# A change to a kernel

A Trainium2 kernel in Tile. Each change is traced through the code before it is run; then its result is given, and at the end why.

## The kernel

This version passes the check below.

~~~python
from contextlib import ExitStack
import concourse.bass as bass
import concourse.tile as tile
from concourse import mybir
from concourse.masks import make_identity
from concourse._compat import with_exitstack
FP = mybir.dt.float32
BF = mybir.dt.bfloat16
I32 = mybir.dt.int32
AF = mybir.ActivationFunctionType
ALU = mybir.AluOpType
AX = mybir.AxisListType
PSUM = bass.MemoryType.PSUM
P = 128
LN_EPS = 1e-5
ATT_EPS = 1e-7
RMS_EPS = 1e-5
NEG = -1.0e30
LOW = -3.0e38
ET = mybir.EngineType
@with_exitstack
def kernel_body(
    ctx: ExitStack,
    tc: tile.TileContext,
    x: bass.AP,
    W: bass.AP,
    Wi: bass.AP,
    Wf: bass.AP,
    Wg: bass.AP,
    conv_i: bass.AP,
    conv_f: bass.AP,
    g_norm: bass.AP,
    Wo: bass.AP,
    gate_w: bass.AP,
    expert_bias: bass.AP,
    w1: bass.AP,
    w2: bass.AP,
    w3: bass.AP,
    out: bass.AP,
):
    nc = tc.nc
    B, T, C = x.shape
    NB = T // P
    NH = W.shape[0] - 3 * C
    HS = C // NH
    HV = HS + 1
    NG = NH // 4
    NE, _, HID = w1.shape
    CK = conv_i.shape[1]
    FCH = [(f, min(P, HID - f)) for f in range(0, HID, P)]
    f0l = FCH[-1][0]
    HT = B // 2 * NB
    NS = (2 * HT * P + NE * (P - 1)) // P
    assert T == 4 * P and C == P and HS == 8
    const = ctx.enter_context(tc.tile_pool(name="const", bufs=1))
    resid = ctx.enter_context(tc.tile_pool(name="resid", bufs=B))
    lnp = ctx.enter_context(tc.tile_pool(name="ln", bufs=1))
    rp = ctx.enter_context(tc.tile_pool(name="route", bufs=1))
    ps_r = ctx.enter_context(tc.tile_pool(name="ps_r", bufs=3, space=PSUM))
    ps_1 = ctx.enter_context(tc.tile_pool(name="ps_1", bufs=1, space=PSUM))
    wnat = const.tile([P, 4, C], FP, tag="wnat", name="wnat")
    xs = []
    for b in range(B):
        xb = resid.tile([P, NB, C], FP, tag="x", name=f"x0_{b}")
        nc.sync.dma_start(out=xb, in_=x[b].rearrange("(n p) c -> p n c", p=P))
        xs.append(xb)
        if b == 0:
            nc.sync.dma_start(
                out=wnat[:, 0:3, :], in_=W[0 : 3 * C, :].rearrange("(k p) c -> p k c", p=P)
            )
            nc.sync.dma_start(out=wnat[:NH, 3, :], in_=W[3 * C : 3 * C + NH, :])
    gnat = const.tile([NE, C], FP, tag="gnat", name="gnat")
    bias8 = const.tile([P, NE], FP, tag="bias8", name="bias8")
    w13 = const.tile([P, NE, 2, HID], FP, tag="w13", name="w13")
    w2s = const.tile([P, NE, len(FCH), C], FP, tag="w2s", name="w2s")
    hw = const.tile([P, 4, C], FP, tag="hw", name="hw")
    cw = const.tile([P, 2, CK], FP, tag="cw", name="cw")
    gn = const.tile([P, 1], FP, tag="gn", name="gn")
    zero = const.tile([P, C], FP, tag="zero", name="zero")
    xg = [tc.dram_tile([NS * P, C], FP, name=f"xg_{q}") for q in range(2)]
    yg = [tc.dram_tile([NS * P, C], FP, name=f"yg_{q}") for q in range(2)]
    def later_loads():
        nc.sync.dma_start(out=gnat, in_=gate_w)
        nc.sync.dma_start(out=bias8, in_=expert_bias.partition_broadcast(P))
        nc.sync.dma_start(out=cw[:, 0, :], in_=conv_i)
        nc.sync.dma_start(out=cw[:, 1, :], in_=conv_f)
        nc.sync.dma_start(out=gn, in_=g_norm.unsqueeze(1))
        for k, w in enumerate((Wi, Wf, Wg, Wo)):
            nc.sync.dma_start(out=hw[:, k, :], in_=w)
        nc.sync.dma_start(out=w13[:, :, 0, :], in_=w1.rearrange("e c f -> c e f"))
        nc.sync.dma_start(out=w13[:, :, 1, :], in_=w3.rearrange("e c f -> c e f"))
        for k, (f0, fn) in enumerate(FCH):
            nc.sync.dma_start(
                out=w2s[:fn, :, k, :], in_=w2[:, f0 : f0 + fn, :].rearrange("e f c -> f e c")
            )
    def clear(q):
        nc.sync.dma_start(
            out=xg[q].rearrange("(n p) c -> p n c", p=P),
            in_=zero.unsqueeze(1).to_broadcast([P, NS, C]),
        )
    ident = const.tile([P, P], FP, tag="ident", name="ident")
    make_identity(nc, ident)
    ones = const.tile([P, P], FP, tag="ones", name="ones")
    nc.gpsimd.memset(ones, 1.0)
    upto = const.tile([P, P], FP, tag="upto", name="upto")
    nc.gpsimd.affine_select(
        out=upto, in_=ones, pattern=[[1, P]], compare_op=ALU.is_ge, fill=0.0,
        base=0, channel_multiplier=-1,
    )
    after = const.tile([P, P], FP, tag="after", name="after")
    nc.gpsimd.affine_select(
        out=after, in_=ones, pattern=[[-1, P]], compare_op=ALU.is_gt, fill=0.0,
        base=0, channel_multiplier=1,
    )
    negm = const.tile([P, P], FP, tag="negm", name="negm")
    nc.vector.tensor_scalar(negm, upto, -NEG, NEG, ALU.mult, ALU.add)
    negm4 = const.tile([P, 4, P], BF, tag="negm4", name="negm4")
    nc.vector.tensor_copy(negm4, negm.unsqueeze(1).to_broadcast([P, 4, P]))
    identb = const.tile([P, P], BF, tag="identb", name="identb")
    nc.vector.tensor_copy(identb, ident)
    mhalf = const.tile([P, 1], FP, tag="mhalf", name="mhalf")
    nc.vector.memset(mhalf, -0.5)
    aeps = const.tile([P, 1], FP, tag="aeps", name="aeps")
    nc.vector.memset(aeps, ATT_EPS)
    upto_b = const.tile([P, P], BF, tag="upto_b", name="upto_b")
    nc.vector.tensor_tensor(upto_b, upto, ident, ALU.subtract)
    ones_b = const.tile([P, P], BF, tag="ones_b", name="ones_b")
    nc.gpsimd.memset(ones_b, 1.0)
    kidx = const.tile([P, HT], FP, tag="kidx", name="kidx")
    jidx = const.tile([P, NS], FP, tag="jidx", name="jidx")
    nc.gpsimd.iota(
        kidx, pattern=[[P, HT]], base=0, channel_multiplier=0,
        allow_small_or_imprecise_dtypes=True,
    )
    nc.gpsimd.iota(
        jidx, pattern=[[1, NS]], base=0, channel_multiplier=0,
        allow_small_or_imprecise_dtypes=True,
    )
    nc.gpsimd.memset(w2s[HID - f0l :, :, len(FCH) - 1, :], 0.0)
    nc.gpsimd.memset(zero, 0.0)
    eidx = const.tile([P, NE], FP, tag="eidx", name="eidx")
    for e in range(NE):
        nc.gpsimd.memset(eidx[:, e : e + 1], float(e - NE))
    END = object()
    def ring(nm):
        return ps_r.tile([P, 2, T], FP, tag="r", name=nm)
    def run(stream):
        for _ in stream:
            pass
    def chain(*streams):
        for s in streams:
            yield from s
    def both(*streams):
        streams = list(streams)
        while streams:
            streams = [s for s in streams if next(s, END) is not END]
            yield
    def skip(n):
        for _ in range(n):
            yield
    def normed(xb, dst, nm):
        st = lnp.tile([P, NB, nc.vector.BN_STATS_DIM], FP, tag="st", name=f"st_{nm}", bufs=2)
        mv = lnp.tile([P, NB, nc.vector.BN_AGGR_DIM], FP, tag="mv", name=f"mv_{nm}", bufs=2)
        for n in range(NB):
            nc.vector.bn_stats(st[:, n, :], xb[:, n, :])
        for n in range(NB):
            nc.vector.bn_aggr(mv[:, n, :], st[:, n, :])
        rs = lnp.tile([P, NB], FP, tag="rs", name=f"rs_{nm}", bufs=2)
        nc.gpsimd.tensor_scalar(rs, mv[:, :, 1], LN_EPS, None, ALU.add)
        nc.gpsimd.tensor_tensor(rs, rs, mhalf[:, 0:1].to_broadcast([P, NB]), ALU.pow)
        for n in range(NB):
            nc.vector.tensor_scalar(
                dst[:, n, :], xb[:, n, :], mv[:, n, 0:1], rs[:, n : n + 1],
                ALU.subtract, ALU.mult,
            )
    def turned(dst, xn, nm):
        ps = ring(f"ps_{nm}")[:, 0, :]
        for n in range(NB):
            nc.tensor.transpose(ps[:, n * P : (n + 1) * P], xn[:, n, :], ident)
        nc.scalar.copy(dst, ps)
    gT = const.tile([P, NE], FP, tag="gT", name="gT")
    hsel = const.tile([P, NG], FP, tag="hsel", name="hsel")
    wT = const.tile([P, 4, P], FP, tag="wT", name="wT")
    wfk = const.tile([P, CK, C], FP, tag="wfk", name="wfk")
    def weights():
        pw = ring("pw")
        p4 = pw[:, 0, :].rearrange("p (k c) -> p k c", k=4)
        for k in range(3):
            nc.tensor.transpose(p4[:, k, :], wnat[:, k, :], ident)
        nc.tensor.transpose(p4[:, 3, :NH], wnat[:NH, 3, :], ident[:NH, :NH])
        nc.scalar.copy(wT[:, 0:3, :], p4[:, 0:3, :])
        nc.scalar.copy(wT[:, 3, :NH], p4[:, 3, :NH])
        nc.vector.tensor_reduce(
            hsel, ident.rearrange("p (j g d) -> p g j d", g=NG, d=HS), AX.XY, ALU.add
        )
    def later_weights():
        pw = ring("pw2")
        nc.tensor.transpose(pw[:, 0, 0:NE], gnat, ident[:NE, :NE])
        nc.vector.tensor_copy(gT, pw[:, 0, 0:NE])
        dg = rp.tile([P, CK, C], FP, tag="xn", name="dg")
        nc.gpsimd.tensor_tensor(
            dg, ident.unsqueeze(1).to_broadcast([P, CK, C]),
            cw[:, 1, :].unsqueeze(2).to_broadcast([P, CK, C]), ALU.mult,
        )
        yield
        pc = ring("pc")[:, 0, :]
        nc.tensor.matmul(pc, ones, dg, start=True, stop=True)
        nc.vector.tensor_tensor(
            wfk, pc.rearrange("p (k c) -> p k c", k=CK),
            hw[:, 1, :].unsqueeze(1).to_broadcast([P, CK, C]), ALU.mult,
        )
        yield
    def attention(first_half_done):
        ctx_a = ExitStack()
        ap1 = ctx_a.enter_context(tc.tile_pool(name="a1", bufs=1))
        ap2 = ctx_a.enter_context(tc.tile_pool(name="a2", bufs=2))
        od = ps_1.tile([P, T], FP, tag="od", name="od")
        oo = ps_1.tile([P, T], FP, tag="oo", name="oo")[:, 0 : (NB - 1) * P]
        nc.vector.memset(od, 0.0)
        nc.vector.memset(oo, 0.0)
        gst = []
        for k in range(2):
            gs = ap1.tile([P, 4, T], BF, tag=f"gs{k}", name=f"gs{k}")
            gt = ap1.tile([P, 4, T], BF, tag=f"gt{k}", name=f"gt{k}")
            nc.gpsimd.memset(gs, 1.0)
            nc.gpsimd.memset(gt, -1.0)
            gst.append((gs, gt))
        pairs = [(i, j) for j in range(NB - 1) for i in range(j + 1, NB)]
        NF = NB - 1
        made = {}
        def gates(b):
            xn = ap1.tile([P, NB, C], FP, tag="xn", name=f"xn_a{b}")
            normed(xs[b], xn, f"a{b}")
            yield
            xnT = ap1.tile([P, T], FP, tag="xnT", name=f"xnT_{b}")
            turned(xnT, xn, f"a{b}")
            yield
            pr = ring(f"pr_{b}")
            for n in range(NB):
                cols = slice(n * P, (n + 1) * P)
                nc.tensor.matmul(
                    pr[:, 0, n * NH : (n + 1) * NH], xnT[:, cols], wT[:, 3, :NH],
                    start=True, stop=True,
                )
            for n in range(NB):
                cols = slice(n * P, (n + 1) * P)
                nc.tensor.matmul(pr[:, 1, cols], xnT[:, cols], wT[:, 2, :], start=True, stop=True)
            r = pr[:, 0, 0 : NB * NH]
            lq = ap1.tile([P, NB * NH], FP, tag="lq", name=f"lq_{b}")
            rneg = ap1.tile([P, NB * NH], FP, tag="rneg", name=f"rneg_{b}")
            nc.vector.tensor_scalar(lq, r, 0.0, None, ALU.min)
            nc.vector.scalar_tensor_tensor(rneg, lq, 2.0, r, ALU.mult, ALU.subtract)
            nc.scalar.activation(rneg, rneg, AF.Exp)
            nc.scalar.activation(rneg, rneg, AF.Ln, bias=ones[:, 0:1])
            v = ap2.tile([P, NB, NH, HV], FP, tag="v", name=f"v_{b}", bufs=3)
            nc.gpsimd.memset(v[:, :, :, HS:HV], 1.0)
            nc.scalar.copy(
                v.rearrange("p n h w -> p (n h) w")[:, :, 0:HS],
                pr[:, 1, :].rearrange("p (n h d) -> p (n h) d", n=NB, d=HS),
            )
            yield
            nc.vector.tensor_tensor(lq, lq, rneg, ALU.subtract)
            pp = ring(f"pqk_{b}")
            for w in range(2):
                nc.tensor.matmul(pp[:, w, :], wT[:, w, :], xnT, start=True, stop=True)
            qT = ap2.tile([P, T], FP, tag="qT", name=f"qT_{b}")
            nc.scalar.copy(qT, pp[:, 0, :])
            kf = ap2.tile([P, T], FP, tag="kf", name=f"kf_{b}")
            nc.vector.tensor_copy(kf, pp[:, 1, :])
            yield
            pg = ring(f"pG_{b}")
            n0, n1, n2 = NB * NH, NF * NH, (NF - 1) * NH
            pe = pg[:, 0, 0 : n0 + n1 + n2]
            nc.tensor.matmul(pe[:, 0:n0], upto, lq, start=True, stop=True)
            nc.tensor.matmul(pe[:, n0 : n0 + n1], after, lq[:, 0:n1], start=True, stop=True)
            nc.tensor.matmul(pe[:, n0 + n1 :], ones, lq[:, NH : NH + n2], start=True, stop=True)
            G3 = ap1.tile([P, 3, NB * NH], BF, tag="G3", name=f"G3_{b}")
            rest = ap1.tile([P, NB * NH], FP, tag="rest", name=f"rest_{b}")
            nc.vector.tensor_copy(
                G3[:, 0, :].rearrange("p (g j n) -> p g j n", g=NG, n=NB),
                pe[:, 0:n0].rearrange("p (n j g) -> p g j n", n=NB, g=NG),
            )
            nc.vector.tensor_tensor(
                rest.rearrange("p (g j n) -> p g j n", g=NG, n=NB),
                pe[:, 0:n0].rearrange("p (n j g) -> p g j n", n=NB, g=NG),
                G3[:, 0, :].rearrange("p (g j n) -> p g j n", g=NG, n=NB), ALU.subtract,
            )
            nc.vector.tensor_copy(G3[:, 1, :], rest)
            nc.vector.tensor_tensor(G3[:, 2, :], rest, G3[:, 1, :], ALU.subtract)
            ab = ap2.tile([P, NF * NH + n1 + n2], FP, tag="ab", name=f"ab_{b}")
            nc.scalar.activation(ab, pe[:, NH:], AF.Exp)
            yield
            pt3 = ring(f"pg3_{b}")[0 : NB * NH, 0, 0 : 3 * P].rearrange("p (r t) -> p r t", r=3)
            for k in range(3):
                nc.tensor.matmul(pt3[:, k, :], G3[:, k, :], identb, start=True, stop=True)
            GT = ap1.tile([NB * NH, 3, P], BF, tag="GT", name=f"GT_{b}")
            nc.scalar.copy(GT, pt3)
            gd = tc.dram_tile([NB * NH, 3, P], BF, name=f"gd_{b}")
            nc.sync.dma_start(out=gd, in_=GT)
            gs, gt = gst[b % 2]
            for g in range(NG):
                rows = gd[4 * NB * g : 4 * NB * (g + 1)].rearrange("m r t -> r m t")
                for r0, dst in ((0, gs), (3, gt)):
                    nc.sync.dma_start(
                        out=dst[32 * g + r0 : 32 * g + r0 + 3].rearrange(
                            "p j (n t) -> p (j n) t", t=P
                        ),
                        in_=rows,
                    )
            o = ap2.tile([P, len(pairs), NH, HV], FP, tag="vo", name=f"vo_{b}")
            a3 = ab.rearrange("p (k h) -> p k h", h=NH)
            for k, (i, j) in enumerate(pairs):
                if i == j + 1:
                    src, by = v[:, j, :, :], NF + j
                else:
                    src, by = o[:, k - 1, :, :], 2 * NF + i - 2
                nc.gpsimd.tensor_tensor(
                    o[:, k, :, :], src, a3[:, by, :].unsqueeze(2).to_broadcast([P, NH, HV]),
                    ALU.mult,
                )
            yb = ap2.tile([P, NB, NH, HV], FP, tag="yb", name=f"yb_{b}")
            made[b] = (qT, kf, v, o, a3, yb)
            yield
        def absolute(dst, src):
            nc.vector.tensor_scalar(
                dst.bitcast(I32), src.bitcast(I32), 0x7FFFFFFF, None, ALU.bitwise_and
            )
        ROUND = (
            ((0, 0, 4),),
            ((1, 1, 3), (3, 3, 1)),
            ((2, 2, 2),),
        )
        AT = {(t, 0): (0, t * P) for t in range(NB)}
        AT.update({(1, 1): (1, 0), (2, 1): (1, P), (3, 1): (1, 2 * P), (3, 3): (1, 3 * P)})
        AT.update({(2, 2): (2, 0), (3, 2): (2, P)})
        def keys(b, g):
            kT = ap2.tile([P, T], FP, tag="kT", name=f"kT_{b}_{g}")
            nc.gpsimd.tensor_scalar(kT, made[b][1], hsel[:, g : g + 1], None, ALU.mult)
            return kT
        def decay(b, g, half, dec):
            gs, gt = gst[b % 2]
            pd = ring(f"pd_{b}_{g}_{half}")
            for k in range(2):
                i = 2 * half + k
                nc.tensor.matmul(pd[:, k, :], identb, negm4, start=True, stop=False)
                for hh in range(4):
                    r, t = slice(32 * g, 32 * g + 6), slice(i * P, (i + 1) * P)
                    nc.tensor.matmul(
                        pd[:, k, hh * P : (hh + 1) * P], gs[r, hh, t], gt[r, hh, t],
                        start=False, stop=(hh == 3),
                    )
            nc.scalar.activation(
                dec[:, 2 * half : 2 * half + 2, :, :],
                pd.rearrange("p k (h t) -> p k h t", h=4), AF.Exp,
            )
        def scores(b, g, qT, kT, rnd):
            sp = [ring(f"s_{b}_{g}_{rnd}_{pair}") for pair in range(2)]
            n = 0
            for s, t0, tn in ROUND[rnd]:
                for hh in range(4):
                    r = slice(32 * hh, 32 * hh + 32)
                    nc.tensor.matmul(
                        sp[hh // 2][:, hh % 2, n : n + tn * P], kT[r, s * P : (s + 1) * P],
                        qT[r, t0 * P : (t0 + tn) * P], start=True, stop=True,
                    )
                n += tn * P
            pas = []
            for pair in range(2):
                pa = ap2.tile([P, 2, n], FP, tag=f"p{rnd}{pair}", name=f"p_{b}_{g}_{rnd}_{pair}")
                absolute(pa, sp[pair][:, :, 0:n])
                pas.append(pa)
            return pas
        def squared(pas):
            for pa in pas:
                nc.scalar.activation(pa, pa, AF.Square, bias=aeps)
        def faded(pas, rnd, dec):
            for pair, pa in enumerate(pas):
                hs = slice(2 * pair, 2 * pair + 2)
                if rnd == 1:
                    d = pa.rearrange("p u (k c) -> p u k c", c=P)[:, :, 0::3, :]
                    e = dec[:, 1::2, hs, :].rearrange("p k u c -> p u k c")
                else:
                    d, e = pa[:, :, 0:P], dec[:, rnd, hs, :]
                nc.gpsimd.tensor_tensor(d, d, e, ALU.mult)
        def values(g, v, o, tiles, jobs):
            for i, j in jobs:
                rnd, c = AT[i, j]
                for hh in range(4):
                    h = NG * hh + g
                    rows = slice(32 * hh, 32 * hh + HV)
                    p = tiles[rnd][hh // 2][:, hh % 2, c : c + P]
                    if i == j:
                        nc.tensor.matmul(
                            od[rows, i * P : (i + 1) * P], v[:, i, h, :], p,
                            start=True, stop=True,
                        )
                    else:
                        nc.tensor.matmul(
                            oo[rows, (i - 1) * P : i * P], o[:, pairs.index((i, j)), h, :], p,
                            start=(j == 0), stop=(j == i - 1),
                        )
        def sums(b, g):
            oos = ap2.tile([P, (NB - 1) * P], FP, tag="oos", name=f"oos_{b}_{g}")
            nc.vector.tensor_copy(oos, oo)
            ods = ap2.tile([P, T], FP, tag="ods", name=f"ods_{b}_{g}")
            nc.scalar.copy(ods, od)
            return oos, ods
        def outputs(b, g, ab, yb, oos, ods):
            pt = ring(f"pt_{b}_{g}").rearrange("p k (n c) -> p (k n) c", c=P)
            for i in range(NB - 1):
                nc.tensor.transpose(pt[:, NB + i, :], oos[:, i * P : (i + 1) * P], ident)
            for i in range(NB):
                nc.tensor.transpose(pt[:, i, :], ods[:, i * P : (i + 1) * P], ident)
            pt = pt.rearrange("p n (h w) -> p n h w", h=4)
            yo = ap1.tile([P, NB - 1, 4, HV], FP, tag="yo", name=f"yo_{b}_{g}")
            nc.vector.tensor_tensor(
                yo, pt[:, NB : 2 * NB - 1, :, 0:HV],
                ab[:, 0 : NB - 1, g::NG].unsqueeze(3).to_broadcast([P, NB - 1, 4, HV]),
                ALU.mult,
            )
            nc.vector.tensor_copy(yb[:, 0, g::NG, :], pt[:, 0, :, 0:HV])
            nc.vector.tensor_tensor(yb[:, 1:, g::NG, :], pt[:, 1:NB, :, 0:HV], yo, ALU.add)
        def finish(b, yb):
            rc = ap1.tile([P, NB * NH], FP, tag="rc", name=f"rc_{b}")
            y = yb.rearrange("p n h w -> p (n h) w")
            nc.vector.reciprocal(rc, y[:, :, HS])
            nc.vector.tensor_tensor(
                y[:, :, 0:HS], y[:, :, 0:HS],
                rc.unsqueeze(2).to_broadcast([P, NB * NH, HS]), ALU.mult,
            )
            x4 = xs[b].rearrange("p n (h d) -> p (n h) d", d=HS)
            nc.vector.tensor_tensor(x4, x4, y[:, :, 0:HS], ALU.add)
        steps = [(b, g) for b in range(B) for g in range(NG)]
        NST = len(steps)
        kts, decs, got = {}, {}, {}
        nexts = [gates(b) for b in range(1, B)]
        run(gates(0))
        later_loads()
        for _ in range(3):
            next(nexts[0])
        second = iter(())
        def decays(n):
            decs[n] = ap2.tile([P, NB, 4, P], FP, tag="dec", name=f"dec_{n}")
            for half in range(2):
                decay(*steps[n], half, decs[n])
        kts[0] = keys(*steps[0])
        for n in range(NST + 2):
            on, prev = n < NST, 0 <= n - 1 < NST
            b, g = steps[min(n, NST - 1)]
            if n + 1 < NST:
                kts[n + 1] = keys(*steps[n + 1])
            tiles = got[n] = {}
            if on:
                tiles[0] = scores(b, g, made[b][0], kts[n], 0)
                squared(tiles[0])
            if prev:
                vb, vg = steps[n - 1]
                v, o = made[vb][2:4]
                values(vg, v, o, got[n - 1], ((0, 0), (1, 0), (2, 0), (1, 1), (2, 1)))
            if on:
                tiles[1] = scores(b, g, made[b][0], kts[n], 1)
                squared(tiles[1])
                if n == 0:
                    decays(0)
                faded(tiles[0], 0, decs[n])
            if n >= 2 * NG + 2:
                next(second, None)
            if prev:
                values(vg, v, o, got[n - 1], ((3, 0), (3, 1), (2, 2), (3, 2), (3, 3)))
            if on:
                tiles[2] = scores(b, g, made[b][0], kts[n], 2)
            if prev:
                copied = sums(vb, vg)
            if n + 1 < NST:
                decays(n + 1)
            if n >= 2 * NG + 2:
                next(second, None)
            if on:
                squared(tiles[2])
                for r in (1, 2):
                    faded(tiles[r], r, decs[n])
            if n >= 2:
                tb, tg = steps[n - 2]
                outputs(tb, tg, *made[tb][4:6], *last)
                if tg == NG - 1:
                    finish(tb, made[tb][5])
            if prev:
                last = copied
            for k, sd in enumerate(nexts):
                if NG * k - 3 <= n < NG * k + 3:
                    next(sd, None)
            if n == NG:
                second = chain(later_weights(), skip(3), first_half_done())
                clear(0)
                clear(1)
            if n >= NG:
                next(second, None)
        run(second)
        ctx_a.close()
    def seqs(q):
        return list(range(q * B // 2, (q + 1) * B // 2))
    dummy = const.tile([P, 1], FP, tag="dummy", name="dummy")
    def route(gen, q, got):
        nm = f"{gen}_{q}"
        xn = rp.tile([P, HT, C], FP, tag="xn", name=f"xn_{nm}")
        bs = seqs(q)
        for k, b in enumerate(bs):
            normed(xs[b], xn[:, k * NB : (k + 1) * NB, :], f"f{nm}_{k}")
            yield
        xnT = rp.tile([P, HT, P], FP, tag="xnT", name=f"xnT_{nm}")
        for k in range(len(bs)):
            turned(
                xnT[:, k * NB : (k + 1) * NB, :].rearrange("p n t -> p (n t)"),
                xn[:, k * NB : (k + 1) * NB, :], f"{nm}_{k}",
            )
            yield
        pl = ring(f"pl_{nm}")[:, 0, 0 : HT * NE].rearrange("p (n e) -> p n e", e=NE)
        for n in range(HT):
            nc.tensor.matmul(pl[:, n, :], xnT[:, n, :], gT, start=True, stop=True)
        def small(tag, dt=FP):
            return rp.tile([P, HT, NE], dt, tag=tag, name=f"{tag}_{nm}")
        def col(tag, dt=FP):
            return rp.tile([P, HT], dt, tag=tag, name=f"{tag}_{nm}")
        def wide(c):
            return c.unsqueeze(2).to_broadcast([P, HT, NE])
        def each(c):
            return c.unsqueeze(1).to_broadcast([P, HT, NE])
        sc, key, hot1, hot2, tmp = (small(t) for t in ("sc", "key", "hot1", "hot2", "tmp"))
        hot = small("hot", BF)
        mx = col("mx")
        yield
        nc.vector.tensor_reduce(mx, pl, AX.X, ALU.max)
        nc.vector.tensor_tensor(sc, pl, wide(mx), ALU.subtract)
        nc.scalar.activation(sc, sc, AF.Exp)
        yield
        nc.vector.tensor_reduce(mx, sc, AX.X, ALU.add)
        nc.vector.reciprocal(mx, mx)
        nc.vector.tensor_tensor(sc, sc, wide(mx), ALU.mult)
        nc.vector.tensor_tensor(key, sc, each(bias8), ALU.add)
        best = col("best")
        for k, h in enumerate((hot1, hot2)):
            if k:
                nc.vector.scalar_tensor_tensor(key, hot1, LOW, key, ALU.mult, ALU.add)
            nc.vector.tensor_reduce(best, key, AX.X, ALU.max)
            nc.vector.tensor_tensor(tmp, key, wide(best), ALU.is_equal)
            nc.vector.tensor_tensor(tmp, tmp, each(eidx), ALU.mult)
            nc.vector.tensor_reduce(best, tmp, AX.X, ALU.min)
            nc.vector.tensor_tensor(h, wide(best), each(eidx), ALU.is_equal)
            yield
        nc.vector.tensor_tensor(hot, hot1, hot2, ALU.add)
        yield
        pp = ring(f"pp_{nm}")[:, 0, 0 : (HT + 1) * NE].rearrange("p (n e) -> p n e", e=NE)
        for n in range(HT):
            for m in range(n):
                nc.tensor.matmul(
                    pp[:, n, :], ones_b, hot[:, m, :], start=(m == 0), stop=False
                )
            nc.tensor.matmul(pp[:, n, :], upto_b, hot[:, n, :], start=(n == 0), stop=True)
        for m in range(HT):
            nc.tensor.matmul(
                pp[:, HT, :], ones_b, hot[:, m, :], start=(m == 0), stop=(m == HT - 1)
            )
        xk = []
        for k, h in enumerate((hot1, hot2)):
            nc.vector.tensor_tensor(tmp, sc, h, ALU.mult)
            nc.vector.tensor_reduce(mx, tmp, AX.X, ALU.add)
            t = rp.tile([P, HT, C], FP, tag=f"xk{k}", name=f"xk{k}_{nm}")
            nc.vector.tensor_tensor(t, xn, mx.unsqueeze(2).to_broadcast([P, HT, C]), ALU.mult)
            xk.append(t)
            yield
        cmp_ = rp.tile([P, NE, HT], FP, tag="cmp", name=f"cmp_{nm}")
        nc.vector.tensor_tensor(
            cmp_, pp[:, HT, :].unsqueeze(2).to_broadcast([P, NE, HT]),
            kidx.unsqueeze(1).to_broadcast([P, NE, HT]), ALU.is_gt,
        )
        nb = rp.tile([P, NE], FP, tag="nb", name=f"nb_{nm}")
        nc.vector.tensor_reduce(nb, cmp_, AX.X, ALU.add)
        end = rp.tile([P, NE], FP, tag="end", name=f"end_{nm}")
        nc.vector.tensor_tensor_scan(end, ones[:, 0:NE], nb, 0.0, ALU.mult, ALU.add)
        nc.vector.tensor_tensor(nb, end, nb, ALU.subtract)
        place = small("place")
        nc.vector.scalar_tensor_tensor(
            place, each(nb), float(P), pp[:, 0:HT, :], ALU.mult, ALU.add
        )
        slots = []
        for k, h in enumerate((hot1, hot2)):
            nc.vector.tensor_tensor(tmp, place, h, ALU.mult)
            nc.vector.tensor_reduce(mx, tmp, AX.X, ALU.add)
            t = rp.tile([P, HT], I32, tag=f"slot{k}", name=f"slot{k}_{nm}", bufs=2)
            nc.vector.tensor_copy(t, mx)
            slots.append(t)
        yield
        past = rp.tile([P, NS, NE], FP, tag="past", name=f"past_{nm}")
        nc.vector.tensor_tensor(
            past, jidx.unsqueeze(2).to_broadcast([P, NS, NE]),
            end.unsqueeze(1).to_broadcast([P, NS, NE]), ALU.is_ge,
        )
        ex = rp.tile([P, NS], FP, tag="ex", name=f"ex_{nm}")
        nc.vector.tensor_reduce(ex, past, AX.X, ALU.add)
        offs = rp.tile([P, (NS + 1) // 2 * 2, 2], I32, tag="offs", name=f"offs_{nm}", bufs=2)
        nc.vector.memset(offs, 0)
        for k, step in enumerate((2 * HID, len(FCH) * C)):
            nc.vector.tensor_scalar(
                offs[:, 0:NS, k], ex, float(NE - 1), float(step), ALU.min, ALU.mult
            )
        puts = []
        for n in range(HT):
            for k in range(2):
                put = nc.gpsimd.indirect_dma_start(
                    out=xg[q], out_offset=bass.IndirectOffsetOnAxis(
                        ap=slots[k][:, n : n + 1], axis=0),
                    in_=xk[k][:, n, :], in_offset=None,
                )
                nc.gpsimd.memset(dummy, 0.0)
                tc.declare_no_dep(
                    put.ins, group=f"put_{nm}", reason="no two tokens have the same place"
                )
                tc.add_to_no_dep_group(f"put_{nm}", put.ins)
                puts.append(put.ins)
                yield
        got.extend((slots, offs, puts))
    def expert_pools():
        fp1 = ctx.enter_context(tc.tile_pool(name="f1", bufs=1))
        fp2 = ctx.enter_context(tc.tile_pool(name="f2", bufs=2))
        HP = len(FCH) * P
        NHB = 4
        hs_ = []
        for k in range(NHB):
            h = fp1.tile([P, HP], FP, tag=f"h{k}", name=f"h{k}")
            nc.gpsimd.memset(h[:, HID:], 0.0)
            hs_.append(h)
        GR = 4
        loaded = {}
        def load(gen, q, got, u):
            n = min(GR, NS - u * GR)
            t = fp2.tile([P, GR, C], FP, tag="xb", name=f"xb_{gen}_{q}_{u}", bufs=3)
            ld = nc.sync.dma_start(
                out=t[:, 0:n, :],
                in_=xg[q][u * GR * P : (u * GR + n) * P, :].rearrange("(n p) c -> p n c", p=P),
            )
            for put in got[2]:
                tc.add_manual_dep(
                    ld.ins, put.name,
                    mybir.DependencyInfo(mybir.DependencyClass.Sync, mybir.DependencyReason.DATA),
                    reason="every row is in its place",
                )
            loaded[gen, q, u] = t
        def blocks(gen, q, got, side, ahead=None):
            nm = f"{gen}_{q}"
            slots, offs, puts = got
            w13f = w13.rearrange("p e w f -> p (e w f)")
            w2f = w2s.rearrange("p e k c -> p (e k c)")
            xT, hT, reg, yb = {}, {}, {}, {}
            def turn_x(u):
                n = min(GR, NS - u * GR)
                pt = ring(f"px_{nm}_{u}")[:, 0, :].rearrange("p (n c) -> p n c", c=C)
                for k in range(n):
                    nc.tensor.transpose(pt[:, k, :], loaded[gen, q, u][:, k, :], ident)
                t = fp2.tile([P, GR, P], FP, tag="xT", name=f"xT_{nm}_{u}")
                nc.vector.tensor_copy(t[:, 0:n, :], pt[:, 0:n, :])
                for k in range(n):
                    xT[u * GR + k] = t[:, k, :]
            def first(j):
                if j % 2 == 0:
                    why = "the expert was limited to the last"
                    _, vals = nc.values_load_multi_w_load_instructions(
                        offs[0:1, j : j + 2, :].rearrange("p j k -> p (j k)"),
                        engines=[ET.PE], min_val=0, max_val=(NE - 1) * 2 * HID,
                        skip_runtime_bounds_check_because=why,
                    )
                    for k in range(2):
                        reg[j + k] = tuple(
                            nc.s_assert_within(
                                vals[2 * k + w], 0, (NE - 1) * step,
                                skip_runtime_bounds_check_because=why,
                            )
                            for w, step in enumerate((2 * HID, len(FCH) * C))
                        )
                ph = ring(f"ph_{nm}_{j}")
                for w in range(2):
                    nc.tensor.matmul(
                        ph[:, w, 0:HID], xT[j], w13f[:, bass.ds(reg[j][0] + w * HID, HID)],
                        start=True, stop=True,
                    )
                sl = fp2.tile([P, HID], FP, tag="sl", name=f"sl_{nm}_{j}")
                nc.scalar.activation(sl, ph[:, 0, 0:HID], AF.Silu)
                nc.vector.tensor_tensor(
                    hs_[j % NHB][:, 0:HID], sl, ph[:, 1, 0:HID], ALU.mult
                )
            def turn_h(j):
                pt = ps_1.tile([P, T], FP, tag="od", name=f"pt_{nm}_{j}")[:, 0:HP]
                for k in range(len(FCH)):
                    cols = slice(k * P, (k + 1) * P)
                    nc.tensor.transpose(pt[:, cols], hs_[j % NHB][:, cols], ident)
                hT[j] = fp2.tile([P, HP], FP, tag="hT", name=f"hT_{nm}_{j}")
                nc.scalar.copy(hT[j], pt)
            def second(j):
                py = ps_1.tile([P, T], FP, tag="oo", name=f"py_{nm}_{j}")[:, 0:C]
                for k in range(len(FCH)):
                    nc.tensor.matmul(
                        py, hT[j][:, k * P : (k + 1) * P],
                        w2f[:, bass.ds(reg[j][1] + k * C, C)],
                        start=(k == 0), stop=(k == len(FCH) - 1),
                    )
                u, n = j // GR, j % GR
                if n == 0:
                    yb[u] = fp2.tile([P, GR, C], FP, tag="yb", name=f"yb_{nm}_{u}")
                nc.scalar.copy(yb[u][:, n, :], py)
                if n == GR - 1 or j == NS - 1:
                    nc.sync.dma_start(
                        out=yg[q][u * GR * P : (j + 1) * P, :].rearrange("(n p) c -> p n c", p=P),
                        in_=yb[u][:, 0 : n + 1, :],
                    )
            groups = (NS + GR - 1) // GR
            for u in range(2):
                if (gen, q, u) not in loaded:
                    load(gen, q, got, u)
            turn_x(0)
            for j in range(NS + 3):
                if j % GR == 0 and j // GR + 2 < groups:
                    load(gen, q, got, j // GR + 2)
                if j < NS:
                    first(j)
                if j % GR == 1 and j // GR + 1 < groups:
                    turn_x(j // GR + 1)
                if 2 <= j <= NS + 1:
                    turn_h(j - 2)
                if j >= 3:
                    second(j - 3)
                next(side, None)
                if j == NS - 2 and ahead is not None and ahead[2]:
                    for u in range(2):
                        load(*ahead, u)
        def combine(gen, q, got, i, store):
            nm = f"{gen}_{q}_{i}"
            slots, b = got[0], seqs(q)[i]
            yk = [
                fp1.tile([P, NB, C], FP, tag=f"yk{k}{i}", name=f"yk{k}_{nm}") for k in range(2)
            ]
            for n in range(NB):
                for k in range(2):
                    c = i * NB + n
                    nc.gpsimd.indirect_dma_start(
                        out=yk[k][:, n, :], out_offset=None, in_=yg[q],
                        in_offset=bass.IndirectOffsetOnAxis(ap=slots[k][:, c : c + 1], axis=0),
                    )
                    yield
            yield from skip(0 if store else 1)
            for k in range(2):
                nc.vector.tensor_tensor(xs[b], xs[b], yk[k], ALU.add)
            if store:
                nc.sync.dma_start(out=out[b].rearrange("(n p) c -> p n c", p=P), in_=xs[b])
            yield
        return load, blocks, combine
    def recurrence_pools():
        hp = ctx.enter_context(tc.tile_pool(name="h", bufs=1))
        PAD = CK - 1
        def hgrn(b):
            xn = hp.tile([P, NB, C], FP, tag="xn", name=f"xn_h{b}")
            normed(xs[b], xn, f"h{b}")
            yield
            xnT = hp.tile([P, PAD + T], FP, tag="xnT", name=f"xnT_h{b}")
            nc.gpsimd.memset(xnT[:, 0:PAD], 0.0)
            turned(xnT[:, PAD:], xn, f"h{b}")
            yield
            pf = ring(f"pf_{b}")
            for k in range(CK):
                nc.tensor.matmul(
                    pf[:, 0, :], wfk[:, k, :], xnT[:, k : k + T],
                    start=(k == 0), stop=(k == CK - 1),
                )
            nc.tensor.matmul(pf[:, 1, :], hw[:, 0, :], xnT[:, PAD:], start=True, stop=True)
            def full(tag):
                return hp.tile([P, T], FP, tag=tag, name=f"{tag}_{b}", bufs=2)
            raw = hp.tile([P, PAD + T], FP, tag="raw", name=f"raw_{b}", bufs=2)
            nc.gpsimd.memset(raw[:, 0:PAD], 0.0)
            nc.scalar.copy(raw[:, PAD:], pf[:, 1, :])
            fg, si, sg, om, o, o2, acc = (
                full(t) for t in ("fg", "si", "sg", "om", "o", "o2", "acc")
            )
            nc.scalar.activation(fg, pf[:, 0, :], AF.Tanh, scale=0.5)
            yield
            nc.gpsimd.tensor_scalar(om, fg, -0.5, 0.5, ALU.mult, ALU.add)
            nc.gpsimd.tensor_scalar(fg, fg, 0.5, 0.5, ALU.mult, ALU.add)
            nc.vector.tensor_scalar(acc, raw[:, 0:T], cw[:, 0, 0:1], None, ALU.mult)
            nc.vector.scalar_tensor_tensor(
                acc, raw[:, 1 : 1 + T], cw[:, 0, 1:2], acc, ALU.mult, ALU.add
            )
            pg = ring(f"pg_{b}")[:, 0, :]
            nc.tensor.matmul(pg, hw[:, 2, :], xnT[:, PAD:], start=True, stop=True)
            yield
            for k in range(2, CK):
                nc.vector.scalar_tensor_tensor(
                    acc, raw[:, k : k + T], cw[:, 0, k : k + 1], acc, ALU.mult, ALU.add
                )
            nc.scalar.activation(sg, pg, AF.Silu)
            yield
            nc.scalar.activation(si, acc, AF.Silu)
            nc.gpsimd.tensor_tensor(si, si, om, ALU.mult)
            yield
            yield
            nc.vector.tensor_tensor_scan(o, fg, si, 0.0, ALU.mult, ALU.add)
            nc.scalar.activation(o2, o, AF.Square)
            yield
            nc.vector.scalar_tensor_tensor(sg, o, gn, sg, ALU.mult, ALU.mult)
            yield
            pss = ring(f"pss_{b}")
            for n in range(NB):
                cols = slice(n * P, (n + 1) * P)
                nc.tensor.matmul(
                    pss[:, 0, n : n + 1], o2[:, cols], ones[:, 0:1], start=True, stop=True
                )
            for n in range(NB):
                cols = slice(n * P, (n + 1) * P)
                nc.tensor.matmul(pss[:, 1, cols], sg[:, cols], hw[:, 3, :], start=True, stop=True)
            ym = hp.tile([P, NB, C], FP, tag="ym", name=f"ym_{b}", bufs=2)
            nc.scalar.copy(ym, pss[:, 1, :].rearrange("p (n c) -> p n c", c=C))
            rr = hp.tile([P, NB], FP, tag="rr", name=f"rr_{b}", bufs=2)
            nc.vector.tensor_scalar(rr, pss[:, 0, 0:NB], 1.0 / C, RMS_EPS, ALU.mult, ALU.add)
            nc.gpsimd.tensor_tensor(rr, rr, mhalf[:, 0:1].to_broadcast([P, NB]), ALU.pow)
            yield
            yield
            for n in range(NB):
                nc.vector.scalar_tensor_tensor(
                    xs[b][:, n, :], ym[:, n, :], rr[:, n : n + 1], xs[b][:, n, :],
                    ALU.mult, ALU.add,
                )
            yield
        return hgrn
    with tc.manual_schedule():
        nc.scalar.preload_act_table_set("natural_log_exp_and_others")
        gots = {(gen, q): [] for gen in (1, 2) for q in range(2)}
        weights()
        attention(lambda: route(1, 0, gots[1, 0]))
        load, blocks, combine = expert_pools()
        hgrn = recurrence_pools()
        def go(gen, q, side, ahead=None):
            blocks(gen, q, gots[gen, q], side, ahead and (*ahead, gots[ahead]))
        def then(gen, q, go_on):
            got = gots[gen, q]
            b0, b1 = seqs(q)
            if go_on:
                yield from both(
                    chain(combine(gen, q, got, 0, False), hgrn(b0)),
                    chain(skip(2 * NB), combine(gen, q, got, 1, False), hgrn(b1)),
                )
                yield from route(gen + 1, q, gots[gen + 1, q])
            else:
                yield from combine(gen, q, got, 0, True)
                yield from combine(gen, q, got, 1, True)
        s = route(1, 1, gots[1, 1])
        go(1, 0, s, (1, 1))
        run(s)
        s = then(1, 0, True)
        go(1, 1, s, (2, 0))
        run(s)
        s = then(1, 1, True)
        go(2, 0, s, (2, 1))
        run(s)
        s = then(2, 0, False)
        go(2, 1, s)
        run(s)
        run(then(2, 1, False))
_INS = [
    "L0_attn_a_x", "L0_attn_a_W", "L0_attn_b_Wi", "L0_attn_b_Wf", "L0_attn_b_Wg",
    "L0_attn_b_conv_i", "L0_attn_b_conv_f", "L0_attn_b_g_norm_weight", "L0_attn_b_Wo",
    "L0_ffn_gate_w", "L0_ffn_expert_bias", "L0_ffn_w1", "L0_ffn_w2", "L0_ffn_w3",
]
_OUTS = [((4, 512, 128), "float32")]
def kernel(**inputs):
    import numpy as _np
    import concourse.bacc as _bacc
    import concourse.tile as _tile
    from concourse import mybir as _mybir
    from concourse.bass_utils import run_bass_kernel_spmd as _run
    nc = _bacc.Bacc("TRN2", target_bir_lowering=False, num_devices=1)
    arrays, args = {}, []
    for name in _INS:
        a = _np.ascontiguousarray(inputs[name])
        arrays[f"in_{name}_dram"] = a
        args.append(nc.dram_tensor(f"in_{name}_dram", a.shape, _mybir.dt.from_np(a.dtype), kind="ExternalInput").ap())
    for i, (shape, dtype) in enumerate(_OUTS):
        dt = _mybir.dt.from_np(_np.dtype(dtype))
        args.append(nc.dram_tensor(f"out_{i}_dram", shape, dt, kind="ExternalOutput").ap())
    with _tile.TileContext(nc) as tc:
        kernel_body(tc, *args)
    r = _run(nc, [arrays], core_ids=[0])
    got = tuple(r.results[0][f"out_{i}_dram"] for i in range(len(_OUTS)))
    return got[0]
~~~

## The check

Each version is built for the chip and then run in the instruction-level simulator with its race detector on. The run must end, and the outputs must be finite and agree with the reference within bounds. A version can fail by a data race, a semaphore race, a deadlock, NaN or inf, wrong values, a read of memory that it has not written, or a refusal by the build. The simulator fills memory that was never written with NaN and refuses most reads of bytes that still belong to an earlier tile. Tile gives a tile its slot at its first write; tiles of one tag take their slots in the order in which the code first writes them, while other ready work may be reordered; a deadlock over slots is found when the kernel is built. The race detector takes semaphore waits and drains, with what follows from them, as order. Queue order serves between TensorE's matmuls and transposes, except in the row-tile case below; on another engine it does not order a compute instruction's write after an earlier compute instruction's read, whatever the distance. It also counts as data races, when nothing orders them, two engines on one PSUM bank and 32-partition quadrant, reads included; two matmuls from different row tiles of one tiling mode into one bank and quadrant; and two Pool instructions in which different Q7 cores both read or both write the same 16 partitions, the cores being counted from each operand's start partition. A wait on an engine's compute instruction covers its earlier compute instructions. Most reads of SBUF or PSUM bytes last written under another tensor's name are refused, padding included.

## Change 1, to the kernel above

~~~diff
--- before.py
+++ after.py
@@ -168,11 +168,13 @@
         rs = lnp.tile([P, NB], FP, tag="rs", name=f"rs_{nm}", bufs=2)
         nc.gpsimd.tensor_scalar(rs, mv[:, :, 1], LN_EPS, None, ALU.add)
         nc.gpsimd.tensor_tensor(rs, rs, mhalf[:, 0:1].to_broadcast([P, NB]), ALU.pow)
+        yield
         for n in range(NB):
             nc.vector.tensor_scalar(
                 dst[:, n, :], xb[:, n, :], mv[:, n, 0:1], rs[:, n : n + 1],
                 ALU.subtract, ALU.mult,
             )
+        yield
     def turned(dst, xn, nm):
         ps = ring(f"ps_{nm}")[:, 0, :]
         for n in range(NB):
@@ -222,16 +224,13 @@
         for k in range(2):
             gs = ap1.tile([P, 4, T], BF, tag=f"gs{k}", name=f"gs{k}")
             gt = ap1.tile([P, 4, T], BF, tag=f"gt{k}", name=f"gt{k}")
-            nc.gpsimd.memset(gs, 1.0)
-            nc.gpsimd.memset(gt, -1.0)
             gst.append((gs, gt))
         pairs = [(i, j) for j in range(NB - 1) for i in range(j + 1, NB)]
         NF = NB - 1
         made = {}
         def gates(b):
             xn = ap1.tile([P, NB, C], FP, tag="xn", name=f"xn_a{b}")
-            normed(xs[b], xn, f"a{b}")
-            yield
+            yield from normed(xs[b], xn, f"a{b}")
             xnT = ap1.tile([P, T], FP, tag="xnT", name=f"xnT_{b}")
             turned(xnT, xn, f"a{b}")
             yield
@@ -263,9 +262,10 @@
             pp = ring(f"pqk_{b}")
             for w in range(2):
                 nc.tensor.matmul(pp[:, w, :], wT[:, w, :], xnT, start=True, stop=True)
-            qT = ap2.tile([P, T], FP, tag="qT", name=f"qT_{b}")
+            qT = ap2.tile([P, T], FP, tag="qT", name=f"qT_{b}", bufs=3)
             nc.scalar.copy(qT, pp[:, 0, :])
-            kf = ap2.tile([P, T], FP, tag="kf", name=f"kf_{b}")
+            yield
+            kf = ap2.tile([P, T], FP, tag="kf", name=f"kf_{b}", bufs=3)
             nc.vector.tensor_copy(kf, pp[:, 1, :])
             yield
             pg = ring(f"pG_{b}")
@@ -287,7 +287,7 @@
             )
             nc.vector.tensor_copy(G3[:, 1, :], rest)
             nc.vector.tensor_tensor(G3[:, 2, :], rest, G3[:, 1, :], ALU.subtract)
-            ab = ap2.tile([P, NF * NH + n1 + n2], FP, tag="ab", name=f"ab_{b}")
+            ab = ap2.tile([P, NF * NH + n1 + n2], FP, tag="ab", name=f"ab_{b}", bufs=3)
             nc.scalar.activation(ab, pe[:, NH:], AF.Exp)
             yield
             pt3 = ring(f"pg3_{b}")[0 : NB * NH, 0, 0 : 3 * P].rearrange("p (r t) -> p r t", r=3)
@@ -298,17 +298,21 @@
             gd = tc.dram_tile([NB * NH, 3, P], BF, name=f"gd_{b}")
             nc.sync.dma_start(out=gd, in_=GT)
             gs, gt = gst[b % 2]
+            other = nc.scalar if b == 0 else nc.sync
             for g in range(NG):
                 rows = gd[4 * NB * g : 4 * NB * (g + 1)].rearrange("m r t -> r m t")
-                for r0, dst in ((0, gs), (3, gt)):
-                    nc.sync.dma_start(
+                for r0, dst, dma in ((0, gs, nc.sync), (3, gt, other)):
+                    dma.dma_start(
                         out=dst[32 * g + r0 : 32 * g + r0 + 3].rearrange(
                             "p j (n t) -> p (j n) t", t=P
                         ),
                         in_=rows,
                     )
-            o = ap2.tile([P, len(pairs), NH, HV], FP, tag="vo", name=f"vo_{b}")
+            yb = ap2.tile([P, NB, NH, HV], FP, tag="yb", name=f"yb_{b}", bufs=3)
+            o = ap2.tile([P, len(pairs), NH, HV], FP, tag="vo", name=f"vo_{b}", bufs=3)
             a3 = ab.rearrange("p (k h) -> p k h", h=NH)
+            made[b] = (qT, kf, v, o, a3, yb)
+            yield
             for k, (i, j) in enumerate(pairs):
                 if i == j + 1:
                     src, by = v[:, j, :, :], NF + j
@@ -318,9 +322,8 @@
                     o[:, k, :, :], src, a3[:, by, :].unsqueeze(2).to_broadcast([P, NH, HV]),
                     ALU.mult,
                 )
-            yb = ap2.tile([P, NB, NH, HV], FP, tag="yb", name=f"yb_{b}")
-            made[b] = (qT, kf, v, o, a3, yb)
-            yield
+                if k % 2:
+                    yield
         def absolute(dst, src):
             nc.vector.tensor_scalar(
                 dst.bitcast(I32), src.bitcast(I32), 0x7FFFFFFF, None, ALU.bitwise_and
@@ -424,26 +427,41 @@
             rc = ap1.tile([P, NB * NH], FP, tag="rc", name=f"rc_{b}")
             y = yb.rearrange("p n h w -> p (n h) w")
             nc.vector.reciprocal(rc, y[:, :, HS])
+            yield
             nc.vector.tensor_tensor(
                 y[:, :, 0:HS], y[:, :, 0:HS],
                 rc.unsqueeze(2).to_broadcast([P, NB * NH, HS]), ALU.mult,
             )
+            yield
             x4 = xs[b].rearrange("p n (h d) -> p (n h) d", d=HS)
             nc.vector.tensor_tensor(x4, x4, y[:, :, 0:HS], ALU.add)
+            yield
         steps = [(b, g) for b in range(B) for g in range(NG)]
         NST = len(steps)
         kts, decs, got = {}, {}, {}
-        nexts = [gates(b) for b in range(1, B)]
-        run(gates(0))
+        ahead = [gates(b) for b in range(B)]
+        ends, second = [], iter(())
+        next(ahead[0])
+        for k in range(2):
+            nc.gpsimd.memset(gst[k][0], 1.0)
+            nc.gpsimd.memset(gst[k][1], -1.0)
+        while 0 not in made:
+            next(ahead[0])
+        kts[0] = keys(*steps[0])
         later_loads()
-        for _ in range(3):
-            next(nexts[0])
-        second = iter(())
+        def point(n, k):
+            for b, st in enumerate(ahead):
+                if NG * (b - 1) - 3 <= n < NG * max(b, 1) and (b < 2 or k % 2):
+                    next(st, None)
+            if k % 2 == 0:
+                for st in ends:
+                    next(st, None)
+            if n > 2 * NG + 2 or (n, k) == (2 * NG + 2, 3):
+                next(second, None)
         def decays(n):
             decs[n] = ap2.tile([P, NB, 4, P], FP, tag="dec", name=f"dec_{n}")
             for half in range(2):
                 decay(*steps[n], half, decs[n])
-        kts[0] = keys(*steps[0])
         for n in range(NST + 2):
             on, prev = n < NST, 0 <= n - 1 < NST
             b, g = steps[min(n, NST - 1)]
@@ -457,24 +475,23 @@
                 vb, vg = steps[n - 1]
                 v, o = made[vb][2:4]
                 values(vg, v, o, got[n - 1], ((0, 0), (1, 0), (2, 0), (1, 1), (2, 1)))
+            point(n, 0)
             if on:
                 tiles[1] = scores(b, g, made[b][0], kts[n], 1)
                 squared(tiles[1])
                 if n == 0:
                     decays(0)
                 faded(tiles[0], 0, decs[n])
-            if n >= 2 * NG + 2:
-                next(second, None)
             if prev:
                 values(vg, v, o, got[n - 1], ((3, 0), (3, 1), (2, 2), (3, 2), (3, 3)))
+            point(n, 1)
             if on:
                 tiles[2] = scores(b, g, made[b][0], kts[n], 2)
             if prev:
                 copied = sums(vb, vg)
             if n + 1 < NST:
                 decays(n + 1)
-            if n >= 2 * NG + 2:
-                next(second, None)
+            point(n, 2)
             if on:
                 squared(tiles[2])
                 for r in (1, 2):
@@ -483,18 +500,17 @@
                 tb, tg = steps[n - 2]
                 outputs(tb, tg, *made[tb][4:6], *last)
                 if tg == NG - 1:
-                    finish(tb, made[tb][5])
+                    ends.append(finish(tb, made[tb][5]))
             if prev:
                 last = copied
-            for k, sd in enumerate(nexts):
-                if NG * k - 3 <= n < NG * k + 3:
-                    next(sd, None)
+            point(n, 3)
             if n == NG:
-                second = chain(later_weights(), skip(3), first_half_done())
+                run(later_weights())
+                second = first_half_done()
                 clear(0)
                 clear(1)
-            if n >= NG:
-                next(second, None)
+        for st in ends:
+            run(st)
         run(second)
         ctx_a.close()
     def seqs(q):
@@ -505,8 +521,7 @@
         xn = rp.tile([P, HT, C], FP, tag="xn", name=f"xn_{nm}")
         bs = seqs(q)
         for k, b in enumerate(bs):
-            normed(xs[b], xn[:, k * NB : (k + 1) * NB, :], f"f{nm}_{k}")
-            yield
+            yield from normed(xs[b], xn[:, k * NB : (k + 1) * NB, :], f"f{nm}_{k}")
         xnT = rp.tile([P, HT, P], FP, tag="xnT", name=f"xnT_{nm}")
         for k in range(len(bs)):
             turned(
@@ -757,8 +772,7 @@
         PAD = CK - 1
         def hgrn(b):
             xn = hp.tile([P, NB, C], FP, tag="xn", name=f"xn_h{b}")
-            normed(xs[b], xn, f"h{b}")
-            yield
+            yield from normed(xs[b], xn, f"h{b}")
             xnT = hp.tile([P, PAD + T], FP, tag="xnT", name=f"xnT_h{b}")
             nc.gpsimd.memset(xnT[:, 0:PAD], 0.0)
             turned(xnT[:, PAD:], xn, f"h{b}")
~~~

### Trace

1. Hunks in order.
- `normed` becomes a generator with two yields; it touches `st`, `mv`, `rs` (bufs=2) and `dst`.
- The `gst` memsets leave the allocation loop.
- `gates` uses `yield from normed`; a yield falls between the `qT` and `kf` copies out of `pqk`. `qT`, `kf`, `ab`, `yb`, `vo` get bufs=3.
- For b=0 the `gt` DMAs go out on `nc.scalar`; `made[b]` is set before the `o` products, which are spread over yields.
- `finish` becomes a generator with three yields.
- The step driver becomes `ahead`, `ends`, `point(n, k)`; `kts[0]` moves up and `later_weights` runs whole at n=4.
- `route` and `hgrn` use `yield from normed`.

2. Constants. C=128 and HS=8 give NH=16, NG=4; B=4, NB=4, NST=16. The yields of `gates` are: two in normed, turned 3, projections 4, qT 5, kf 6, prefix sums 7, `made` 8, products 9 to 11. Call 12 ends it.

3. Is `made[0]` ready, and is its `o` written in time? `while 0 not in made` stops at call 8. The window for b=0 is -7 <= n < 4, and `b < 2` makes every point count. Points (0,0), (0,1), (0,2) write pairs 0-1, 2-3, 4-5. The first `values` reading `o` is at n=1. Every pair is written before it is read.

4. b=1: window n=0..3, four calls each. Call 8 is (1,3), call 12 is (2,3). `keys` and `decays` for step 4 come at n=3, and `values` for it at n=5. b=2: window n=1..7 with odd k only, so call 8 is (4,3) and call 12 is (6,3); step 8 is wanted from n=7. b=3: window n=5..11, call 8 is (8,3), call 12 is (10,3); step 12 is wanted from n=11 and its `o` at n=13. The lookups in `made` are satisfied for all four batches.

5. Could the new DMAs overwrite `gst` planes still wanted? b=2 writes `gst[0]` at (4,3). Its old readers are decays(0..3), the last issued at n=2. b=3 writes `gst[1]` at (8,3), and decays(7) was issued at n=6. Right data each time.

6. Memsets of `gst`: they are issued after call 1 of gates(0), while the DMAs into rows 32g..32g+5 come in call 8. `gs[r]` and `gt[r]` read six rows: three from the DMA and three from the memset, under the same tile names. A scalar-issued plain DMA is HWDGE, allowed by the Trainium skill (DMA: Bandwidth & Descriptors). It has SBUF and DRAM operands only, and Tile supplies the waits on `gd` and on the memset.

7. Single-buffer tiles with overlapping generators. `xn_a1` is written at (0,1) and read at (0,2); `xn_a2` is written at (1,3). `xnT_1` is last read at call 5, (1,0); `xnT_2` is written at (2,1). `lq_1` is last read at call 7, (1,2); `lq_2` is written at (2,3). `GT_1` is done at (1,3). b=3 begins at n=5, after call 8 of b=2. No first write stands ahead of an old tile's last read.

8. Three-slot tiles with four batches. `v_3` is written at call 4, (6,3); `v_0` is last read at n=4. `qT_3` and `kf_3` come at n=7; `qT_0` ends at n=3. `ab_3` is written at (8,1); `ab_0` is last read in outputs at n=5. `vo_3` is first written at (9,1); `vo_0` ends at n=4. `yb_3` is first written in outputs at n=14; `yb_0` ends in finish at (7,0). No slot cycle here.

9. PSUM ring: does the new yield starve three slots? `pqk_b` is held from call 5 to call 6: for b=1 (1,0) to (1,1), around two `scores` tiles, giving 1+2=3. For b=2 it is held (3,1) to (3,3): two scores tiles, then decay tiles one at a time, then `pt`. b=3 is the same at n=7. Is a second ring tile held at those times? `second` starts at (10,3), and b=1 has finished by n=3. In `route`, `pl` is held (12,1) to (12,2) and `pp` (13,2) to (14,0), after all gates. A hold beside two scores tiles leaves exactly enough, and its release needs only the copy at the next point. The `kf` copy itself reads no later ring tile.

10. Banks: two per ring tile makes 6, plus `od` and `oo`, total 8. In `pqk`, ScalarE reads plane 0 and VectorE plane 1, separate banks.

11. finish against route. finish(0) is appended at n=5; its steps run at (6,0), (6,2), (7,0). finish(1) is appended at n=9: (10,0), (10,2), (11,0). Route statistics for `xs[0]` come at (10,3) and for `xs[1]` at call 3, (11,1), after the residual add at (11,0). Is this off by one? Call 2 at (11,0) stops at normed's second yield, so stats for `xs[1]` wait for (11,1). finish(3) is appended at n=17 and drained by `for st in ends: run(st)` before route(1,1). `rc` has one buffer, and its users are four steps apart.

12. `xb` must stay fixed across the new yield in normed. Nothing updates the same `xs[b]` between the halves: finish(b) ends earlier, and hgrn's own update is at its end. At most two normed generators overlap, against bufs=2; the hgrn pair keeps its stagger of 8, so its single-buffer `xn` and `xnT` remain apart.

13. `later_weights` at n=4: `dg` shares the rp tag `xn` with route and is read by the `pc` matmul before route writes. `cw`, `hw`, `gnat` loads were issued earlier. `puts` keep their group, and `clear` still precedes them. Route is longer by two, but `ahead[2]` at j=NS-2 guards an unfinished route and `run(s)` completes it.

14. Space. Growth is 2048+2048+512+3456+2304 = 10368 B per partition. Taking NE=8, CK=4 and HID near 341 (the shapes are not printed): const about 48200, resid 8192, ln 400, route 19900, a1 23100. a2 is 38016 for the enlarged tags, v included, plus 4096+16384+40960+7168 = 106624. The sum is about 206400 against about 208 KiB usable (the Trainium skill, SBUF page). It fits by roughly 6.6 KB, unless HID is much larger.

15. Weighing. No race, stale name or slot cycle came out. The riskiest new access is the `kf` read of `pqk_b` across a yield, closed by the single held tile beside two `scores` tiles; the space margin is the remaining doubt. The forecast is that the version passes.

Verdict before the run: it passes the check (chance of passing: 85 in 100).

### Result

The version passed the check. It also gave the right result on a Trainium2 chip.

## Why change 1 passed

A near version deadlocked:

~~~text
DeadlockException: Deadlock detected!
Tile qT_2_648 (needed by I-649, InstTensorCopy from kernel.py::266) is waiting for a slot of tag 'qT' of pool 'a2' (bufs=2); all of that tag's slots are held by qT_0_219, qT_1_448.
Tile pd_0_3_0_707 (needed by I-708, InstMatmult from kernel.py::348) is waiting for a slot of tag 'r' of pool 'ps_r' (bufs=3); all of that tag's slots are held by pqk_2_645, s_0_2_2_0_692, s_0_2_2_1_693.
If the tiles on a line above must be live at the same time, raise bufs= for their tag or give some of them another tag.
  line 899, in kernel: with _tile.TileContext(nc) as tc:
~~~

From that version to this one:

~~~diff
--- before.py
+++ after.py
@@ -263,8 +263,8 @@
             for w in range(2):
                 nc.tensor.matmul(pp[:, w, :], wT[:, w, :], xnT, start=True, stop=True)
-            qT = ap2.tile([P, T], FP, tag="qT", name=f"qT_{b}")
+            qT = ap2.tile([P, T], FP, tag="qT", name=f"qT_{b}", bufs=3)
             nc.scalar.copy(qT, pp[:, 0, :])
             yield
-            kf = ap2.tile([P, T], FP, tag="kf", name=f"kf_{b}")
+            kf = ap2.tile([P, T], FP, tag="kf", name=f"kf_{b}", bufs=3)
             nc.vector.tensor_copy(kf, pp[:, 1, :])
             yield
@@ -288,5 +288,5 @@
             nc.vector.tensor_copy(G3[:, 1, :], rest)
             nc.vector.tensor_tensor(G3[:, 2, :], rest, G3[:, 1, :], ALU.subtract)
-            ab = ap2.tile([P, NF * NH + n1 + n2], FP, tag="ab", name=f"ab_{b}")
+            ab = ap2.tile([P, NF * NH + n1 + n2], FP, tag="ab", name=f"ab_{b}", bufs=3)
             nc.scalar.activation(ab, pe[:, NH:], AF.Exp)
             yield
@@ -309,6 +309,6 @@
                         in_=rows,
                     )
-            yb = ap2.tile([P, NB, NH, HV], FP, tag="yb", name=f"yb_{b}")
-            o = ap2.tile([P, len(pairs), NH, HV], FP, tag="vo", name=f"vo_{b}")
+            yb = ap2.tile([P, NB, NH, HV], FP, tag="yb", name=f"yb_{b}", bufs=3)
+            o = ap2.tile([P, len(pairs), NH, HV], FP, tag="vo", name=f"vo_{b}", bufs=3)
             a3 = ab.rearrange("p (k h) -> p k h", h=NH)
             made[b] = (qT, kf, v, o, a3, yb)
@@ -452,10 +452,10 @@
         def point(n, k):
             for b, st in enumerate(ahead):
-                if NG * (b - 1) - 3 <= n < NG * b and (n < NG or k % 2):
+                if NG * (b - 1) - 3 <= n < NG * max(b, 1) and (b < 2 or k % 2):
                     next(st, None)
             if k % 2 == 0:
                 for st in ends:
                     next(st, None)
-            if n > 2 * NG + 1 or (n, k) == (2 * NG + 1, 3):
+            if n > 2 * NG + 2 or (n, k) == (2 * NG + 2, 3):
                 next(second, None)
         def decays(n):
~~~

The break was closest where `pqk_b` stays in the ring until both its copies have run, the first of which writes `qT`. With `bufs=3` on tag `qT`, `qT_2` takes a free slot. `qT_3`, at (7,1), then takes the slot of `qT_0`, last read by the step-3 scores at n=3.

In the near version `qT` had two slots, held by `qT_0` and `qT_1`. Its condition `(n < NG or k % 2)` advanced b=2 at every point while n<4, so call 5 (`pqk_2` and the `qT_2` copy) came at (2,0). `qT_0` could not be freed before the step-3 scores. Those stand on TensorE behind `pd_0_3_0`, from `decays(3)` at n=2. That tile found the ring held by `pqk_2` and the two `s_0_2_2` tiles, and `pqk_2` was waiting for the `qT_2` copy. Why the two score tiles were also still held is not named; likely work queued behind the stalled copy.

The passing version also moves call 5 of b=2 to (3,1), through `(b < 2 or k % 2)`. Either edit alone is not run. The deciding rule, that a tile waits while its tag's slots are all held, comes from the message.

The trace in hindsight. Steps 8 and 9 decide it: step 8 counts the `qT` slots, and step 9 counts `pqk_b` beside two scores tiles. One phrase in step 9 is false: "its release needs only the copy at the next point". Release also needs `nc.scalar.copy(qT, pp[:, 0, :])` in call 5, which needs a free `qT` slot. That is the link in the near version's message. Step 8's count closes it, but the trace never joins the two, and step 15 names the `kf` read instead. The call positions and the growth of 10368 B recount correctly. Step 14 guesses NE, CK and HID, which are not printed. The pass settles that the space fits, but not the 6.6 KB margin.

To carry over. When a yield or an earlier call leaves a PSUM ring tile waiting for a copy, check that the copy's destination tag has a free slot at that point. If it does not, check whether the slot's last reader stands behind a later request for the same ring.
